# A change to a kernel

A Trainium2 kernel in raw Bass. Each change is traced through the code before it is run; then its result is given, and at the end why.

## The inputs

From the reference program:

~~~python
kernel_name = 'mk_adj_preln_d1_adj_r2_cb8bfc'
_drawn_inputs = setup_inputs
def setup_inputs(seed: int=0):
    np.random.seed(seed)
    _w = jnp.asarray
    def _rec_inputs():
        import jax
        import jax.numpy as jnp
        _gk = jax.random.key(seed)
        x = -0.0002928 + 1 * jax.random.normal(jax.random.fold_in(_gk, 1), (4096, 256), jnp.float32)
        _a = jax.random.bernoulli(jax.random.fold_in(_gk, 2), 0.000976562, (4096, 4096))
        adj = _a.astype(jnp.int32)
        return (x, adj)
    x, adj = _rec_inputs()
    def _L0_gnn_setup():
        import jax, jax.numpy as jnp
        import numpy as np
        N_X, N_NEIGH, D_IN, D_HID, D_OUT = (4096, 4096, 256, 32, 128)
        NEG_BIG = -9000000000000000.0
        key = jax.random.key(seed)
        ks = jax.random.split(key, 16)
        s_in = 1.0 / np.sqrt(D_IN)
        s_hid = 1.0 / np.sqrt(D_HID)
        return {'x': jax.random.normal(ks[0], (N_X, D_IN), jnp.float32), 'neigh': jax.random.normal(ks[1], (N_NEIGH, D_IN), jnp.float32), 'adj': jax.random.randint(ks[2], (N_X, N_NEIGH), 0, 2, jnp.int32), 'Wx1': jax.random.uniform(ks[3], (D_IN, D_HID), jnp.float32, -s_in, s_in), 'bx1': jnp.zeros((D_HID,), jnp.float32), 'Wx2': jax.random.uniform(ks[4], (D_HID, D_HID), jnp.float32, -s_hid, s_hid), 'bx2': jnp.zeros((D_HID,), jnp.float32), 'Wn1': jax.random.uniform(ks[5], (D_IN, D_HID), jnp.float32, -s_in, s_in), 'bn1': jnp.zeros((D_HID,), jnp.float32), 'Wn2': jax.random.uniform(ks[6], (D_HID, D_HID), jnp.float32, -s_hid, s_hid), 'bn2': jnp.zeros((D_HID,), jnp.float32), 'Wv': jax.random.uniform(ks[7], (D_IN, D_OUT), jnp.float32, -s_in, s_in), 'bv': jnp.zeros((D_OUT,), jnp.float32), 'Wfx': jax.random.uniform(ks[8], (D_IN, D_OUT), jnp.float32, -s_in, s_in), 'bfx': jnp.zeros((D_OUT,), jnp.float32)}
    _L0_gnn_all = _L0_gnn_setup()
    _L0_gnn_in = {k: v for k, v in _L0_gnn_all.items() if k in ('neigh', 'Wx1', 'bx1', 'Wx2', 'bx2', 'Wn1', 'bn1', 'Wn2', 'bn2', 'Wv', 'bv', 'Wfx', 'bfx')}
    del _L0_gnn_all
    return {'x': x, 'adj': adj, 'L0_gnn_neigh': _L0_gnn_in['neigh'], 'L0_gnn_Wx1': _L0_gnn_in['Wx1'], 'L0_gnn_bx1': _L0_gnn_in['bx1'], 'L0_gnn_Wx2': _L0_gnn_in['Wx2'], 'L0_gnn_bx2': _L0_gnn_in['bx2'], 'L0_gnn_Wn1': _L0_gnn_in['Wn1'], 'L0_gnn_bn1': _L0_gnn_in['bn1'], 'L0_gnn_Wn2': _L0_gnn_in['Wn2'], 'L0_gnn_bn2': _L0_gnn_in['bn2'], 'L0_gnn_Wv': _L0_gnn_in['Wv'], 'L0_gnn_bv': _L0_gnn_in['bv'], 'L0_gnn_Wfx': _L0_gnn_in['Wfx'], 'L0_gnn_bfx': _L0_gnn_in['bfx']}
def setup_inputs(seed=0):
    import zlib
    import numpy as np
    out = dict(_drawn_inputs(seed))
    spreads = {'L0_gnn_bx1': (0.0, 2.0),
     'L0_gnn_bx2': (0.0, 0.585),
     'L0_gnn_bn1': (0.0, 2.0),
     'L0_gnn_bn2': (0.0, 2.0),
     'L0_gnn_bv': (0.0, 0.1),
     'L0_gnn_bfx': (0.0, 0.1)}
    factors = {'L0_gnn_Wx1': 8.0, 'L0_gnn_Wx2': 8.0, 'L0_gnn_Wn1': 8.0, 'L0_gnn_Wn2': 8.0}
    for name, (base, spread) in spreads.items():
        noise = np.random.default_rng([zlib.crc32(name.encode()), seed]).standard_normal(out[name].shape)
        drawn = base * np.exp(spread * noise) if base else spread * noise
        out[name] = jnp.asarray(drawn.astype(out[name].dtype))
    for name, factor in factors.items():
        out[name] = (out[name] * factor).astype(out[name].dtype)
    return out
~~~

## The kernel

This version passes the check below. Parts that the changes do not touch are left out, as marked.

~~~python
import concourse.bass as bass
from concourse import mybir
from contextlib import ExitStack
def preln_gnn(nc, x, adj, neighT, wide, hidden, out):
    f32, bf16, f16, i32, u32 = (mybir.dt.float32, mybir.dt.bfloat16, mybir.dt.float16, mybir.dt.int32,
                                mybir.dt.uint32)
    ALU = mybir.AluOpType
    ACT = mybir.ActivationFunctionType
    AX = mybir.AxisListType
    P = 128
    N, D = x.shape
    M = adj.shape[1]
    KD = D // P
    R = 4
    G = N // (P * R)
    NT = N // P
    GW = P * R
    H = hidden.shape[0]
    DO = D // 2
    TW = DO + H
# ... lines 21 to 24 left out
    CELL = 512
# ... lines 26 to 29 left out
    RANKS = 16
    J = 3
    X = RANKS - J
    E = 7
    W = E * P // R
    CHUNKS = [(W * r // P, (W * (r + 1) - 1) // P + 1) for r in range(R)]
# ... lines 36 to 41 stand in the diff
    LP = WIN[-1] + W
    GAPS = [(WIN[r] + W, WIN[r + 1]) for r in range(R - 1)]
    PICK = [[WIN[r] - W * r + P * c for c in range(E)] for r in range(R)]
    EXPBITS = 0x7F800000
    ROWBASE = (127 + 9) * 512
    NONE = 8192
    PKX, PKS, PKR, PKQ = 0, X, X + 1, X + 2
    PKW = X + 2 + H
    assert N == M and KD == 2 and CELL * NK == M and NK == 8
    x_v = x.rearrange("(g p r) d -> g p r d", p=P, r=R)
    adj_v = adj.rearrange("(g p r) m -> g p r m", p=P, r=R)
    out_v = out.rearrange("(g p r) d -> g p r d", p=P, r=R)
    PARTS = [[(0, R // 2), (R // 2, R)]] * G
    ROOTS = [(0, 1), (1, 2), (2, 4), (4, 6), (6, 8)]
    ROOTS_BY = [next(n for n, (g0, g1) in enumerate(ROOTS) if g0 <= g < g1) + 1 for g in range(G)]
    PARTS_BY = [sum(len(PARTS[i]) for i in range(g + 1)) for g in range(G)]
    ctx = ExitStack()
    with ctx:
        def sb(name, shape, dt=f32):
            return ctx.enter_context(nc.sbuf_tensor(name, shape, dt))
        def sem(name):
            return ctx.enter_context(nc.semaphore(name))
        table = nc.dram_tensor("table", (M + 1, TW), f32).ap()
# ... lines 65 to 69 left out
        before = sb("before", [P, P], bf16)
# ... lines 71 to 100 left out
        xall = sb("xall", [P, NT, D])
# ... lines 102 to 108 left out
        pk = sb("pk", [P, NT, PKW + 1])
# ... lines 110 to 131 left out
        unmask = [sb(f"unmask{b}", [P, R, RANKS]) for b in range(2)]
        index = [sb(f"index{b}", [P, R, RANKS], u32) for b in range(2)]
# ... lines 134 to 139 left out
        pick = [pickall[:, b] for b in range(2)]
# ... lines 141 to 144 left out
        pickT = [pickT0[:],
                 taball[:].rearrange("p b r w -> p (b r w)")[:, 0:NP * P].rearrange("p (n w) -> p n w", n=NP)]
        got = [sb(f"got{b}", [P, E, PKW]) for b in range(2)]
        slot = [sb(f"slot{b}", [P, E, X]) for b in range(2)]
# ... lines 149 to 151 left out
        NCB = 3
        colsall = sb("colsall", [P, NCB, R * J + E, TW])
        cols = [colsall[:, b, 0:R * J].rearrange("p (r j) w -> p r j w", j=J) for b in range(NCB)]
        chunk = [colsall[:, b, R * J:] for b in range(NCB)]
        staged = colsall[:].rearrange("p b n w -> p (b n w)")[:, 0:NT * D].rearrange("p (g k w) -> p g k w", g=G, k=KD)
        prod = wide_all[:, 0:R * J * H].rearrange("p (r j h) -> p r j h", r=R, j=J)
        prodx = sb("prodx", [P, E, H])
        rawscore = sb("rawscore", [P, R, J])
        xscore = sb("xscore", [P, E])
        spread = sb("spread", [P, E, X])
        score = sb("score", [P, R, RANKS])
        leak = sb("leak", [P, R, RANKS])
        masked_s = leak
        smax = sb("smax", [P, R])
        prob = sb("prob", [P, R, RANKS])
        zsum = sb("zsum", [P, R])
        zinv = sb("zinv", [P, R])
        pnorm = sb("pnorm", [P, R, RANKS])
        backx = sb("backx", [P, E, X])
        xprob = sb("xprob", [P, E])
        bad = sb("bad", [P, 2, NT])
        badsum = sb("badsum", [P, 1])
        flag = sb("flag", [1, 1], i32)
# ... lines 175 to 179 left out
        V = spare[:, 0:MC * DO].rearrange("p (c d) -> p c d", d=DO)
        na = spare[:, MC * DO:MC * TW].rearrange("p (c h) -> p c h", h=H)
        negpart = [spare[:, MC * TW + 512 * k:MC * TW + 512 * (k + 1)] for k in range(2)]
        PT = [spare[:, MC * TW + 512 * (2 + k):MC * TW + 512 * (3 + k)] for k in range(2)]
        d_q = hgrp[:].rearrange("p r d -> p (r d)")[:, 0:R * (H + 1)].rearrange("p (r h) -> p r h", r=R)
        xag = rowsT[0][0:H + 1, 0, :]
        TAIL = MC * TW + 512 * 4
        xres = spare[:, TAIL:TAIL + R * DO].rearrange("p (r d) -> p r d", r=R)
        right = spare[:, TAIL + R * DO:TAIL + 2 * R * DO].rearrange("p (r d) -> p r d", r=R)
# ... lines 189 to 193 left out
        psS = [ctx.enter_context(nc.psum_tensor(f"psS{b}", [P, 512], f32)) for b in range(2)]
        psT2 = ctx.enter_context(nc.psum_tensor("psT2", [P, 1024], f32))
        psT = [psT2[:, 512 * k:512 * (k + 1)] for k in range(KD)]
        psW = ctx.enter_context(nc.psum_tensor("psW", [P, 1024], f32))
        psE = ctx.enter_context(nc.psum_tensor("psE", [P, 512], f32))
        psO = ctx.enter_context(nc.psum_tensor("psO", [P, 512], f32))
        psN = [psW[:], psT2[:]]
        psN_v = [t.rearrange("p (a w) -> p a w", a=2)[:, :, 0:2 * TW].rearrange("p a (b w) -> p a b w", b=2) for t in psN]
        psW_v = psN_v[0]
        psTx = psT[0][:, 0:P]
        psQ = psT[1][:, 0:R * (H + 1)]
        psStart = psE[:, 376:376 + R]
        psPick = psE[:, 0:E * PKW].rearrange("p (e w) -> p e w", e=E)
        psSpread = psO[:, 0:R * X].rearrange("p (r w) -> p r w", r=R)
        psBack = psO[:, 64:64 + E * X].rearrange("p (e w) -> p e w", e=E)
# ... lines 209 to 214 stand in the diff
        x_weights_loaded = sem("x_weights_loaded")
        NNW, NXW = 1, 3
        filled = sem("filled")
        consts_ready = sem("consts_ready")
# ... lines 219 to 238 left out
        h_ready = sem("h_ready")
# ... lines 240 to 270 left out
        got_ready = sem("got_ready")
        slot_ready = sem("slot_ready")
        slotx_ready = sem("slotx_ready")
        xsum_ready = sem("xsum_ready")
        xindex_ready = sem("xindex_ready")
        pickT_ready = sem("pickT_ready")
# ... lines 277 to 282 stand in the diff
        raw_ready = sem("raw_ready")
        xscore_ready = sem("xscore_ready")
        spread_ready = sem("spread_ready")
        spread_made = sem("spread_made")
        score_ready = sem("score_ready")
        leak_ready = sem("leak_ready")
        masked_ready = sem("masked_ready")
        smax_ready = sem("smax_ready")
        shifted = sem("shifted")
        exp_ready = sem("exp_ready")
        zsum_ready = sem("zsum_ready")
        zinv_ready = sem("zinv_ready")
        pnorm_ready = sem("pnorm_ready")
        back_made = sem("back_made")
        backx_ready = sem("backx_ready")
        xprob_ready = sem("xprob_ready")
        own_added = sem("own_added")
        xweighted = sem("xweighted")
        mixed = sem("mixed")
        result_ready = sem("result_ready")
        out_stored = sem("out_stored")
        check_step = sem("check_step")
        check_sum = sem("check_sum")
        flag_ready = sem("flag_ready")
# ... lines 307 to 329 left out
        def tiles(g):
            return slice(R * g, R * (g + 1))
        def groups(g0, g1):
            return slice(R * g0, R * g1)
        def exists(g):
            return 0 <= g < G
        block = ctx.enter_context(nc.Block())
        @block.sync
        def _(sp):
            def load_adj(t):
                if t >= NA:
                    sp.wait_ge(adj_read, t - NA + 1)
                sp.dma_start(adjt[t % NA][:], adj_v[t // R, :, t % R, :]).then_inc(adj_loaded[t % NA], 16)
            def load_x(g):
                sp.dma_start(xall[:, tiles(g), :], x_v[g]).then_inc(x_loaded[g], 16)
            sp.dma_start(wide_all[:, 0:KD * TW + TW], wide[0:P, 0:KD * TW + TW]).then_inc(n_weights_loaded, 16)
            for j in range(1, G, 2):
                sp.dma_start(staged[:, j], neighT[j]).then_inc(n_loaded[j], 16)
            def store(g):
                sp.wait_ge(result_ready, g + 1)
                sp.dma_start(out_v[g], xall[:, tiles(g), :]).then_inc(out_stored, 16)
# ... lines 351 to 353 left out
            sp.wait_ge(table_stored[5], 16)
            load_adj(2)
            load_x(1)
            for t in range(NA, NT):
                load_adj(t)
                if t in (R, R + 1, R + 2):
# ... lines 360 to 367 stand in the diff
                sp.dma_start(V, tab_r[:, :, 0:DO]).then_inc(d_table, 16)
                sp.dma_start(na, tab_r[:, :, DO:TW]).then_inc(d_table, 16)
                for r in range(2):
                    sp.dma_start(d_adjt[r], adj_v[0, :, r, :]).then_inc(d_adj[r], 16)
                def dense_loads(g, last):
                    sp.wait_ge(d_right, R * g + 1)
                    sp.dma_start(xres, x_v[g, :, :, DO:D]).then_inc(d_xres, 16)
                    for r in range(2, R):
                        sp.wait_ge(d_mask, R * g + r - 1)
                        sp.dma_start(d_adjt[r % 2], adj_v[g, :, r, :]).then_inc(d_adj[r % 2], 16)
                    for r in range(0 if last else 2):
                        sp.wait_ge(d_mask, R * g + r + 3)
                        sp.dma_start(d_adjt[r], adj_v[g + 1, :, r, :]).then_inc(d_adj[r], 16)
# ... lines 381 to 387 stand in the diff
            def fill(t, v):
                nc.gpsimd.memset(t, v).then_inc(filled, 1)
                nfilled[0] += 1
            def select(m, op, fill_, base, mult=1, step=-1, n=P):
                pool.wait_ge(filled, nfilled[0])
                nc.gpsimd.affine_select(out=m, in_=m, compare_op=op, fill=fill_, base=base,
                                        pattern=[[step, n]], channel_multiplier=mult).then_inc(filled, 1)
                nfilled[0] += 1
            def count_up(t, n, base, mult=0, step=1):
                nc.gpsimd.iota(t, pattern=[[step, n]], base=base, channel_multiplier=mult,
                               allow_small_or_imprecise_dtypes=True).then_inc(consts_ready, 1)
            def add_values(j):
                pool.wait_ge(tab_ready, j + 1)
                pool.wait_ge(vsum_added, j)
                nc.gpsimd.tensor_tensor(vsum, vsum, tab[j][:, :, 0:DO], ALU.add).then_inc(vsum_added, 1)
            def roots(n):
                g0, g1 = ROOTS[n]
                ts = groups(g0, g1)
                pool.wait_ge(var_ready, R * g1)
                nc.gpsimd.tensor_scalar(vareps[:, ts], meanvar[:, ts, 1], EPS, None, ALU.add).then_inc(vareps_ready, 1)
                pool.wait_ge(vareps_ready, n + 1)
                nc.gpsimd.tensor_tensor(rstd[:, ts], vareps[:, ts], halfneg[:, 0:R * (g1 - g0)], ALU.pow).then_inc(rstd_ready, 1)
            def gather(g):
                b = g % NCB
                def own(r):
                    for j in range(J):
                        nc.gpsimd.indirect_dma_start(cols[b][:, r, j, :], None, table[:, :],
                                                     bass.IndirectOffsetOnAxis(ap=index[g % 2][:, r, j:j + 1], axis=0),
                                                     bounds_check=bound, oob_is_err=False).then_inc(gathered[b], 16)
# ... lines 417 to 427 stand in the diff
                    if i == 1 and g in (0, 2, 4):
                        roots({0: 1, 2: 3, 4: 4}[g])
                    pool.wait_ge(index_ready, PARTS_BY[g] - len(PARTS[g]) + i + 1)
                    for r in range(r0, r1):
# ... lines 432 to 451 left out
            nc.gpsimd.iota(negslot[:], pattern=[[P, E], [-1, X]], base=0, channel_multiplier=0,
# ... lines 453 to 459 left out
            nc.gpsimd.memset(spare[:, NT * D:], 0.0).then_inc(consts_ready, 1)
            nc.gpsimd.iota(pk[:, :, PKR:PKR + 1].rearrange("p (a b) o -> p a (b o)", b=2), pattern=[[0, NT // 2], [-P, 2]],
# ... lines 462 to 474 left out
            bound = pool.to_reg(M)
# ... lines 476 to 478 left out
        def _(pe):
            def turn_x(g):
# ... lines 481 to 488 left out
                for k in range(KD):
                    for r in range(R):
                        last = nc.tensor.transpose(psT[k][:, r * P:(r + 1) * P], hgrp[:, r, k * P:(k + 1) * P], ident[:])
                last.then_inc(turned, 1)
            def wide_n(j):
# ... lines 494 to 496 left out
                for r in range(R):
                    for k in range(KD):
                        o = 512 * (r // 2) + TW * (r % 2)
                        last = nc.tensor.matmul(psN[j % 2][:, o:o + TW], staged[:, j, k, r * P:(r + 1) * P],
                                                wide_w["n"][:, k, :], start=k == 0, stop=k == KD - 1)
                last.then_inc(wide_made, 1)
            def wide_x(g):
# ... lines 504 to 509 left out
                for r in range(R):
# ... lines 511 to 514 left out
                    for k in range(KD):
                        last = nc.tensor.matmul(psW[:, o:o + TW], rowsT[g % 2][:, k, r * P:(r + 1) * P],
# ... lines 517 to 531 left out
            def search(t):
# ... lines 533 to 537 left out
                for k in range(NK):
                    last = nc.tensor.matmul(psS[b][:], bitdiag[:, k, :], bits[c][:, k * CELL:(k + 1) * CELL],
# ... lines 540 to 549 left out
            def pick_extra(g):
# ... lines 551 to 555 left out
                for r, c in PAIRS:
                    o = PICK[r][c]
                    last = nc.tensor.matmul(psPick[:, c, :], pick[g % 2][:, o:o + P], pk[:, R * g + r, 0:PKW],
                                            start=r == OF[c][0], stop=r == OF[c][-1])
                last.then_inc(picked, 1)
            def spread_scores(g):
                pe.wait_ge(spread_ready, g + 1)
                pe.wait_ge(pickT_ready, g + 1)
                if g > 0:
                    pe.wait_ge(result_ready, g)
                for r in range(R):
                    c0, c1 = CHUNKS[r]
                    for c in range(c0, c1):
                        last = nc.tensor.matmul(psSpread[:, r, :], pickT[g % 2][:, PAIRS.index((r, c)), :], spread[:, c, :],
                                                start=c == c0, stop=c == c1 - 1)
                last.then_inc(spread_made, 1)
            def give_back(g):
                pe.wait_ge(pnorm_ready, g + 1)
                for r, c in PAIRS:
                    o = PICK[r][c]
                    last = nc.tensor.matmul(psBack[:, c, :], pick[g % 2][:, o:o + P], pnorm[:, r, J:RANKS],
                                            start=r == OF[c][0], stop=r == OF[c][-1])
                last.then_inc(back_made, 1)
            def mix(g):
                b = g % NCB
                pe.wait_ge(xweighted, g + 1)
                pe.wait_ge(backx_ready, g + 1)
                for r in range(R):
                    c0, c1 = CHUNKS[r]
                    for c in range(c0, c1):
# ... lines 586 to 591 stand in the diff
            def warm_up(n):
                pe.wait_ge(qw_ready, 2 + R)
                for k in range(n):
                    nc.tensor.matmul(psO[:], identb[:], bitdiag[:, 0:4, :].rearrange("p k w -> p (k w)"), start=True, stop=True)
            def keep_warm(n):
                pe.wait_ge(cells_kept, SEG * NT)
                for k in range(n):
                    nc.tensor.matmul(psS[0][:], bitdiag[:, k % NK, :], bits[(NT - 1) % NB][:, 0:CELL], start=True, stop=True)
# ... lines 600 to 609 left out
            for r in range(R):
                last = nc.tensor.matmul(psMean, meanw[:], vsum[:, r, :], start=r == 0, stop=r == R - 1)
            last.then_inc(mean_made, 1)
# ... lines 613 to 628 left out
            for i in range(-1, G):
                f = i + 2
                if i == G - 2:
                    keep_warm(8)
                if i >= 0 and exists(i + 1):
                    place_extra(i + 1)
                if i == G - 2:
                    keep_warm(7)
                if exists(f):
                    search(R * f + 1)
                if i >= 0 and exists(i + 1):
                    pick_extra(i + 1)
# ... lines 641 to 658 stand in the diff
                if exists(i):
                    mix(i)
                if exists(f):
                    turn_tx(f)
                    make_q(f)
                if exists(f + 1):
                    search(R * (f + 1))
                    turn_x(f + 1)
# ... lines 667 to 673 stand in the diff
                        pe.wait_ge(d_naT_copied, q)
                    for c in range(4):
                        last = nc.tensor.transpose(dbank[q % 2][0:H, c * P:(c + 1) * P], na[:, 4 * q + c, :], ident[:])
                    last.then_inc(d_naT, 1)
                pe.wait_ge(d_naT_copied, Q + 1)
                with pe.Fori(0, G) as g:
                    pe.wait_ge(d_qcopied, g + 1)
                    pe.sem_inc(pe_gate, 1)
                    for r in range(R):
                        last = nc.tensor.transpose(dbank[5][0:H + 1, r * P:(r + 1) * P], d_q[:, r, :], ident[:])
                    last.then_inc(d_qturned, 1)
                    pe.wait_ge(d_xag, g + 1)
                    for r in range(R):
# ... lines 687 to 693 left out
                        def weights_T(u):
                            pe.wait_ge(d_pt[u % 2], (Q // 2) * t + u // 2 + 1)
                            for c in range(4):
                                last = nc.tensor.transpose(dbank[2 + u % 2][:, c * P:(c + 1) * P],
                                                           L[:, (4 * u + c) * P:(4 * u + c + 1) * P], ident[:])
                            last.then_inc(d_xpose, 1)
# ... lines 700 to 702 left out
                        for u in range(Q):
# ... lines 704 to 706 left out
                            for c in range(4):
                                last = nc.tensor.matmul(dbank[4][:, 0:DO], PT[u % 2][:, c * P:(c + 1) * P], V[:, 4 * u + c, :],
# ... lines 709 to 711 left out
        def _(act):
# ... lines 713 to 768 left out
            def extra_rows(g):
                b = g % 2
                act.wait_ge(got_ready, g + 1)
                if g >= 2:
                    act.wait_ge(mixed, g - 1)
# ... lines 774 to 776 left out
                for n, (r, c) in enumerate(PAIRS):
                    nc.scalar.activation(pickT[b][:, n, :], rowno[:, P * (r % 2):P * (r % 2 + 1)], ACT.Square,
                                         bias=got[b][:, c, PKR:PKR + 1]).then_inc(away_from, 1)
                act.wait_ge(away_from, NP * (g + 1))
                nc.scalar.activation(pickT[b], pickT[b], ACT.Relu, bias=1.0, scale=-1.0).then_inc(pickT_ready, 1)
            def exponentials(g):
                act.wait_ge(shifted, g + 1)
                nc.scalar.activation(prob[:], masked_s[:], ACT.Exp).then_inc(exp_ready, 1)
# ... lines 785 to 799 left out
            for i in range(-1, G):
                f = i + 2
                if exists(f):
                    copy_T(f)
                    read_adj(R * f + 2)
                if i >= 0 and exists(i + 1):
# ... lines 806 to 813 stand in the diff
                    normalise(f + 1)
                    read_adj(R * (f + 1))
                if exists(f):
                    tanh_hid(f)
                    copy_txT(f)
                if exists(f + 1):
                    read_adj(R * (f + 1) + 1)
# ... lines 821 to 827 stand in the diff
                    act.wait_ge(d_qturned, g)
                    nc.scalar.activation(d_q, pk[:, bass.ds(g * R, R), PKQ:PKW + 1], ACT.Copy).then_inc(d_qcopied, 1)
                    act.wait_ge(d_qturned, g + 1)
                    act.wait_ge(d_right, R * g + 1)
                    nc.scalar.activation(xag, dbank[5][0:H + 1, :], ACT.Copy).then_inc(d_xag, 1)
                    for r in range(R):
# ... lines 834 to 838 left out
                        act.wait_ge(d_nmax, t + 1)
                        act.wait_ge(d_rinv, t + 1)
                        nc.scalar.activation(L, L, ACT.Exp, bias=nmax[:], accum_out=rsum[:]).then_inc(d_exp, 1)
                        for u in range(0, Q, 2):
# ... lines 843 to 849 stand in the diff
        def _(dve):
            def table_rows(j):
                dve.wait_ge(wide_made, j + 1)
                if j == 0:
                    dve.wait_ge(n_weights_loaded, 16 * NNW)
                nc.vector.tensor_tensor(tab[j].rearrange("p (a c) w -> p a c w", a=2), psN_v[j % 2],
                                        bias_n.unsqueeze(1).unsqueeze(1).to_broadcast([P, 2, 2, TW]),
                                        ALU.add).then_inc(tab_ready, 1)
            def moments(g):
# ... lines 859 to 861 left out
                for r in range(R):
                    nc.vector.bn_stats(stats[:, r, :], xall[:, R * g + r, :]).then_inc(stats_ready, 1)
# ... lines 864 to 866 left out
            def shifts(g):
                dve.wait_ge(rstd_ready, ROOTS_BY[g])
                dve.wait_ge(var_ready, R * (g + 1))
                nc.vector.scalar_tensor_tensor(shift[:, tiles(g)], meanvar[:, tiles(g), 0], -1.0, rstd[:, tiles(g)],
                                               ALU.mult, ALU.mult).then_inc(shift_ready, 1)
            def left_half(g):
                dve.wait_ge(wide_made, G + g + 1)
                dve.wait_ge(h_ready, R * (g + 1))
                xl = xall[:, tiles(g), 0:DO].rearrange("p (a c) w -> p a c w", a=2)
                nc.vector.tensor_tensor(xl, psW_v[:, :, :, 0:DO], xl, ALU.add).then_inc(left_ready, 1)
            def keep_q(g):
                dve.wait_ge(q_made, g + 1)
                nc.vector.tensor_copy(pk[:, tiles(g), PKQ:PKW + 1], psQ.rearrange("p (r h) -> p r h", r=R)).then_inc(q_ready, 1)
# ... lines 880 to 887 left out
            def rank(g, part):
                r0, r1 = PARTS[g][part]
# ... lines 890 to 911 left out
            def decode(g, part):
                b = g % 2
                r0, r1 = PARTS[g][part]
                n, rs, ts = r1 - r0, slice(r0, r1), slice(R * g + r0, R * g + r1)
# ... lines 916 to 973 left out
            def own_products(g):
                b = g % NCB
                dve.wait_ge(gathered[b], 16 * R * J * (g // NCB + 1))
                nc.vector.tensor_tensor(prod, cols[b][:, :, :, DO:TW],
                                        pk[:, tiles(g), PKQ:PKW].unsqueeze(2).to_broadcast([P, R, J, H]),
                                        ALU.mult).then_inc(prod_ready, 1)
# ... lines 980 to 994 left out
            def softmax_in(g):
# ... lines 996 to 998 left out
                dve.wait_ge(score_ready, 2 * g + 2)
                nc.vector.scalar_tensor_tensor(leak[:], score[:], 0.01, score[:], ALU.mult, ALU.max).then_inc(leak_ready, 1)
                dve.wait_ge(leak_ready, g + 1)
                nc.vector.tensor_tensor(leak[:], leak[:], unmask[g % 2][:], ALU.add).then_inc(masked_ready, 1)
                dve.wait_ge(masked_ready, g + 1)
                nc.vector.tensor_reduce(smax[:], leak[:], AX.X, ALU.max).then_inc(smax_ready, 1)
                dve.wait_ge(smax_ready, g + 1)
                nc.vector.tensor_tensor(masked_s[:], leak[:], smax[:].unsqueeze(2).to_broadcast([P, R, RANKS]),
                                        ALU.subtract).then_inc(shifted, 1)
            def softmax_out(g):
                dve.wait_ge(exp_ready, g + 1)
                nc.vector.tensor_reduce(zsum[:], prob[:], AX.X, ALU.add).then_inc(zsum_ready, 1)
                dve.wait_ge(zsum_ready, g + 1)
                nc.vector.reciprocal(zinv[:], zsum[:]).then_inc(zinv_ready, 1)
                dve.wait_ge(zinv_ready, g + 1)
                nc.vector.tensor_tensor(pnorm[:], prob[:], zinv[:].unsqueeze(2).to_broadcast([P, R, RANKS]),
                                        ALU.mult).then_inc(pnorm_ready, 1)
            def own_sum(g, js):
                b = g % NCB
                dve.wait_ge(pnorm_ready, g + 1)
                dve.wait_ge(h_ready, R * (g + 1))
                for j in js:
                    for r in range(R):
                        if j > 0:
                            dve.wait_ge(own_added, R * (J * g + j - 1) + r + 1)
                        xr = xall[:, R * g + r, DO:D]
                        nc.vector.scalar_tensor_tensor(xr, cols[b][:, r, j, 0:DO], pnorm[:, r, j:j + 1], xr,
                                                       ALU.mult, ALU.add).then_inc(own_added, 1)
            def weigh_extra(g):
                b = g % NCB
                dve.wait_ge(back_made, g + 1)
                nc.vector.tensor_tensor(backx[:], psBack, slot[g % 2][:], ALU.mult).then_inc(backx_ready, 1)
                dve.wait_ge(backx_ready, g + 1)
                nc.vector.tensor_reduce(xprob[:], backx[:], AX.X, ALU.add).then_inc(xprob_ready, 1)
                dve.wait_ge(xprob_ready, g + 1)
# ... lines 1034 to 1039 stand in the diff
                dve.wait_ge(own_added, R * J * (g + 1))
                nc.vector.tensor_tensor(xr, psMix, xr, ALU.add).then_inc(result_ready, 1)
            def prepare():
                dve.wait_ge(qw_made, 1)
                dve.wait_ge(qw_ready, 1)
                for r in range(R):
                    nc.vector.tensor_copy(qw[r * H:(r + 1) * H, r, :], psPrep[r * H:(r + 1) * H, 0:H + 1]).then_inc(qw_ready, 1)
            def prepare_bias():
                dve.wait_ge(qw_made, 2)
                nc.vector.tensor_copy(qb[:], psPrep[0:1, 0:H + 1].unsqueeze(1).to_broadcast([1, R, H + 1])).then_inc(qw_ready, 1)
            def split_bias():
# ... lines 1051 to 1053 left out
                nc.vector.tensor_tensor(bias_rest[:, 0, :], bias_x[:], bias_part[:, 0, :], ALU.subtract).then_inc(bias_ready, 1)
# ... lines 1055 to 1057 left out
                nc.vector.tensor_tensor(bias_rest[:, 1, :], bias_rest[:, 0, :], bias_part[:, 1, :], ALU.subtract).then_inc(bias_ready, 1)
# ... lines 1059 to 1061 left out
                for i in range(3):
                    nc.vector.tensor_copy(bias_rows[32 * i:32 * i + 1, :, :],
                                          bias_part[32 * i:32 * i + 1, i, :].unsqueeze(1).to_broadcast([1, 2, TW])).then_inc(bias_ready, 1)
# ... lines 1065 to 1068 left out
            for k in range(NK):
                nc.vector.tensor_scalar(bitdiag[:, k, :], ident[:], float(CELL * 2 ** k), None,
                                        ALU.mult).then_inc(bitdiag_ready, 1)
# ... lines 1072 to 1083 left out
            nc.vector.tensor_copy(vmean[:, 0:DO], psMean).then_inc(vmean_copied, 1)
# ... lines 1085 to 1090 left out
            moments(1)
            cells(2)
            cells(3)
            shifts(1)
# ... lines 1095 to 1101 stand in the diff
                if exists(f):
                    cells(R * f)
                if i == -1:
                    moments(2)
                    moments(3)
                if exists(i):
                    own_scores(i)
                if exists(i + 1):
                    extra_index(i + 1)
                if exists(f):
                    cells(R * f + 1)
                if exists(i):
                    softmax_in(i)
                if exists(f):
                    rank(f, 0)
                if exists(i):
                    softmax_out(i)
# ... lines 1119 to 1125 stand in the diff
                    left_half(f)
# ... lines 1127 to 1136 stand in the diff
                    cells(R * f + 3)
                if exists(f):
                    rank(f, len(PARTS[f]) - 1)
                if exists(i):
                    result(i)
                if exists(f):
                    keep_q(f)
                    decode(f, len(PARTS[f]) - 1)
                if i == G - 2:
                    dve.wait_ge(adj_read, NT)
                    nc.vector.tensor_tensor(bad[:, 0, :], adjsum[:], count[:], ALU.not_equal).then_inc(check_step, 1)
# ... lines 1148 to 1153 stand in the diff
                dve.sem_inc(d_leaky, 2)
                dve.sem_inc(d_pt[1], 1)
                dve.sem_inc(d_right, 1)
                dve.sem_inc(d_rinv, 1)
# ... lines 1158 to 1161 left out
                with dve.Fori(0, G) as g:
                    for r in range(R):
                        t = R * g + r
                        dve.wait_ge(d_adj[r % 2], 32 * g + 16 * (r // 2) + 16)
                        nc.vector.tensor_scalar(masked, d_adjt[r % 2], 0.0, -BIG, ALU.is_le, ALU.mult).then_inc(d_mask, 1)
                        for q in range(Q):
                            dve.wait_ge(d_neg, Q * t + q + 1)
                            dve.sem_inc(dve_gate, 1)
                            nc.vector.tensor_tensor_reduce(out=L[:, q * 512:(q + 1) * 512], in0=dbank[q % 2],
                                                           in1=negpart[q % 2], scale=1.0, scalar=-3.0e38,
                                                           op0=ALU.add, op1=ALU.max,
                                                           accum_out=cmax[:, q:q + 1]).then_inc(d_leaky, 1)
                        dve.wait_ge(d_leaky, Q * (t + 1) + 2)
                        nc.vector.tensor_reduce(rmax[:], cmax[:], AX.X, ALU.max).then_inc(d_rmax, 1)
                        dve.wait_ge(d_rmax, t + 1)
                        nc.vector.tensor_scalar(nmax[:], rmax[:], -1.0, None, ALU.mult).then_inc(d_nmax, 1)
# ... lines 1178 to 1181 left out
                        nc.vector.reciprocal(rinv[:], rsum[:]).then_inc(d_rinv, 1)
# ... lines 1183 to 1187 left out
                        nc.vector.scalar_tensor_tensor(right[:, r, :], dbank[4][:, 0:DO], rinv[:], xres[:, r, :],
                                                       ALU.mult, ALU.add).then_inc(d_right, 1)
_WEIGHTS = ["Wx1", "bx1", "Wx2", "bx2", "Wn1", "bn1", "Wn2", "bn2", "Wv", "bv", "Wfx", "bfx"]
def kernel(**inputs):
# ... lines 1192 to 1198 left out
    P, R = 128, 4
    M, D = neigh.shape
    H = Wx1.shape[1]
# ... lines 1202 to 1217 left out
~~~

## The check

Each version is built for the chip and then run in the instruction-level simulator with its race detector on. The run must end, and the outputs must be finite and agree with the reference within bounds. A version can fail by a data race, a semaphore race, a deadlock, NaN or inf, wrong values, a read of memory that it has not written, or a refusal by the build. The simulator fills memory that was never written with NaN and refuses most reads of bytes that still belong to an earlier tile.

## Change 1, to the kernel above

~~~diff
--- before.py
+++ after.py
@@ -36,6 +36,10 @@
     OF = [[r for r in range(R) if CHUNKS[r][0] <= c < CHUNKS[r][1]] for c in range(E)]
     PAIRS = [(r, c) for c in range(E) for r in OF[c]]
     NP = len(PAIRS)
+    HALF = [range(0, R // 2), range(R // 2, R)]
+    HC = CHUNKS[R // 2 - 1][1]
+    HFROM = [0, E - HC]
+    assert CHUNKS[R // 2][0] == E - HC
     WIN = [0]
     for r in range(1, R):
         WIN.append(WIN[-1] + W + max(P * CHUNKS[r - 1][1] - W * r, W * r - P * CHUNKS[r][0]))
@@ -209,6 +213,8 @@
         psMix = psO[:].rearrange("p (r w) -> p r w", r=R)
         psMean = psE[0:1, 384:384 + DO]
         psCheck = psE[:, 380:381]
+        psSpreadL = psE[:, 0:R * X].rearrange("p (r w) -> p r w", r=R)
+        psBackL = [psE[:, 64 + HC * X * h:64 + HC * X * (h + 1)].rearrange("p (e w) -> p e w", e=HC) for h in range(2)]
         psPrep = psO[:, 300:300 + H + 1]
         dbank = [psS[0][:], psS[1][:], psT[0], psT[1], psO[:], psW[:, 0:512]]
         n_weights_loaded = sem("n_weights_loaded")
@@ -277,6 +283,7 @@
         away_from = sem("away_from")
         gathered = [sem(f"gathered{b}") for b in range(NCB)]
         xgathered = [sem(f"xgathered{b}") for b in range(NCB)]
+        xgathered_late = sem("xgathered_late")
         last_rows = sem("last_rows")
         prod_ready = sem("prod_ready")
         prodx_ready = sem("prodx_ready")
@@ -360,8 +367,12 @@
                     load_x(t - 2)
                 if t % R == 1 and t >= 2 * R and t // R + 3 < G:
                     load_x(t // R + 3)
-            for g in range(G):
+            for g in range(G - 1):
                 store(g)
+            for h in range(2):
+                sp.wait_ge(result_ready, G + h)
+                r0, r1 = HALF[h][0], HALF[h][-1] + 1
+                sp.dma_start(out_v[G - 1, :, r0:r1, :], xall[:, R * (G - 1) + r0:R * (G - 1) + r1, :]).then_inc(out_stored, 16)
             sp.wait_ge(flag_ready, 1)
             incomplete = sp.value_load(flag[0:1, 0:1], min_val=0, max_val=1)
             with sp.If(incomplete != 0):
@@ -381,7 +392,7 @@
                 with sp.Fori(0, G - 1) as g:
                     dense_loads(g, False)
                 dense_loads(G - 1, True)
-            sp.wait_ge(out_stored, 16 * G)
+            sp.wait_ge(out_stored, 16 * (G + 1))
         @block.gpsimd
         def _(pool):
             nfilled = [0]
@@ -417,11 +428,12 @@
                 def others():
                     pool.wait_ge(xindex_ready, g + 1)
                     for e in range(E):
-                        if g == G - 1 and e == E - 2:
+                        if g == G - 1 and e == HC - 2:
                             pool.sem_inc(last_rows, 1)
                         nc.gpsimd.indirect_dma_start(chunk[b][:, e, :], None, table[:, :],
                                                      bass.IndirectOffsetOnAxis(ap=xindex[:, e:e + 1], axis=0),
-                                                     bounds_check=bound, oob_is_err=False).then_inc(xgathered[b], 16)
+                                                     bounds_check=bound, oob_is_err=False
+                                                     ).then_inc(xgathered_late if g == G - 1 and e >= HC else xgathered[b], 16)
                 if g >= NCB:
                     pool.wait_ge(mixed, g - NCB + 1)
                 for i, (r0, r1) in enumerate(PARTS[g]):
@@ -586,6 +598,38 @@
                         last = nc.tensor.matmul(psMix[:, r, :], pickT[g % 2][:, PAIRS.index((r, c)), :], chunk[b][:, c, 0:DO],
                                                 start=c == c0, stop=c == c1 - 1)
                 last.then_inc(mixed, 1)
+            def spread_half(h):
+                g = G - 1
+                pe.wait_ge(spread_ready, G + h)
+                pe.wait_ge(pickT_ready, G)
+                pe.wait_ge(got_ready, G)
+                for r in HALF[h]:
+                    c0, c1 = CHUNKS[r]
+                    for c in range(c0, c1):
+                        last = nc.tensor.matmul(psSpreadL[:, r, :], pickT[g % 2][:, PAIRS.index((r, c)), :], spread[:, c, :],
+                                                start=c == c0, stop=c == c1 - 1)
+                last.then_inc(spread_made, 1)
+            def give_back_half(h):
+                g = G - 1
+                pe.wait_ge(pnorm_ready, G + h)
+                for c in range(HFROM[h], HFROM[h] + HC):
+                    of = [r for r in OF[c] if r in HALF[h]]
+                    for r in of:
+                        o = PICK[r][c]
+                        last = nc.tensor.matmul(psBackL[h][:, c - HFROM[h], :], pick[g % 2][:, o:o + P], pnorm[:, r, J:RANKS],
+                                                start=r == of[0], stop=r == of[-1])
+                last.then_inc(back_made, 1)
+            def mix_half(h):
+                g = G - 1
+                pe.wait_ge(xweighted, G + h)
+                pe.wait_ge(result_ready, G - 1)
+                for r in HALF[h]:
+                    c0, c1 = CHUNKS[r]
+                    for c in range(c0, c1):
+                        last = nc.tensor.matmul(psMix[:, r, :], pickT[g % 2][:, PAIRS.index((r, c)), :],
+                                                chunk[(g + 1 + h) % NCB][:, c - HFROM[h], 0:DO],
+                                                start=c == c0, stop=c == c1 - 1)
+                last.then_inc(mixed, 1)
             def check():
                 pe.wait_ge(check_step, 6)
                 nc.tensor.matmul(psCheck, onesf[:], badsum[:], start=True, stop=True).then_inc(check_sum, 1)
@@ -641,18 +685,28 @@
                 if i == G - 1:
                     pe.wait_ge(last_rows, 1)
                     keep_warm(12)
+                    spread_half(0)
+                    check()
+                    keep_warm(5)
+                    give_back_half(0)
+                    keep_warm(2)
+                    spread_half(1)
+                    mix_half(0)
+                    keep_warm(2)
+                    give_back_half(1)
+                    keep_warm(3)
+                    mix_half(1)
+                    break
                 if exists(i):
                     spread_scores(i)
-                if i == G - 1:
-                    check()
-                if i >= G - 2:
+                if i == G - 2:
                     keep_warm(7)
                 if exists(f):
                     search(R * f + 2)
                     wide_x(f)
                 if exists(i):
                     give_back(i)
-                if i >= G - 2:
+                if i == G - 2:
                     keep_warm(6)
                 if exists(f):
                     search(R * f + 3)
@@ -667,7 +721,7 @@
             pe.wait_ge(flag_ready, 1)
             incomplete = pe.value_load(flag[0:1, 0:1], min_val=0, max_val=1)
             with pe.If(incomplete != 0):
-                pe.wait_ge(result_ready, G)
+                pe.wait_ge(result_ready, G + 1)
                 pe.wait_ge(d_table, 32)
                 for q in range(Q):
                     if q >= 2:
@@ -806,8 +860,13 @@
                     keep_picked(i + 1)
                 if exists(i + 1):
                     extra_rows(i + 1)
-                if exists(i):
+                if exists(i) and i < G - 1:
                     exponentials(i)
+                if i == G - 1:
+                    for h in range(2):
+                        rs = slice(HALF[h][0], HALF[h][-1] + 1)
+                        act.wait_ge(shifted, G + h)
+                        nc.scalar.activation(prob[:, rs], masked_s[:, rs], ACT.Exp).then_inc(exp_ready, 1)
                 if exists(f):
                     read_adj(R * f + 3)
                 if exists(f + 1):
@@ -821,7 +880,7 @@
             act.wait_ge(flag_ready, 1)
             incomplete = act.value_load(flag[0:1, 0:1], min_val=0, max_val=1)
             with act.If(incomplete != 0):
-                act.wait_ge(result_ready, G)
+                act.wait_ge(result_ready, G + 1)
                 act.sem_inc(d_pt[0], 1)
                 act.sem_inc(d_stored, 16)
                 with act.Fori(0, G) as g:
@@ -843,7 +902,7 @@
                             act.wait_ge(d_xpose, Q * t + u + 1)
                             nc.scalar.activation(PT[0], dbank[2], ACT.Copy).then_inc(d_pt[0], 1)
                     act.wait_ge(d_right, R * (g + 1) + 1)
-                    act.wait_ge(out_stored, 16 * G)
+                    act.wait_ge(out_stored, 16 * (G + 1))
                     act.dma_start(out_v[g, :, :, DO:D], right).then_inc(d_stored, 16)
                 act.wait_ge(d_stored, 16 * (G + 1))
         @block.vector
@@ -1034,6 +1093,91 @@
                 theirs = chunk[b][:, :, 0:DO]
                 nc.vector.tensor_tensor(theirs, theirs, xprob[:].unsqueeze(2).to_broadcast([P, E, DO]),
                                         ALU.mult).then_inc(xweighted, 1)
+            def own_half():
+                g = G - 1
+                own_products(g)
+                dve.wait_ge(prod_ready, g + 1)
+                nc.vector.tensor_reduce(rawscore[:], prod, AX.X, ALU.add).then_inc(raw_ready, 1)
+                dve.wait_ge(raw_ready, g + 1)
+                nc.vector.tensor_tensor(score[:, :, 0:J], rawscore[:], pk[:, tiles(g), PKW:PKW + 1].to_broadcast([P, R, J]),
+                                        ALU.add).then_inc(score_ready, 1)
+            def scores_half(h):
+                g = G - 1
+                b = g % NCB
+                cs = slice(0, HC) if h == 0 else slice(HC, E)
+                if h == 0:
+                    dve.wait_ge(xgathered[b], 16 * (E * (g // NCB) + HC))
+                else:
+                    dve.wait_ge(xgathered_late, 16 * (E - HC))
+                nc.vector.tensor_tensor(prodx[:, cs], chunk[b][:, cs, DO:TW], got[g % 2][:, cs, PKQ:PKW], ALU.mult).then_inc(prodx_ready, 1)
+                dve.wait_ge(prodx_ready, G + h)
+                nc.vector.tensor_reduce(xscore[:, cs], prodx[:, cs], AX.X, ALU.add).then_inc(xscore_ready, 1)
+                dve.wait_ge(xscore_ready, G + h)
+                nc.vector.tensor_tensor(spread[:, cs], slot[g % 2][:, cs], xscore[:, cs].unsqueeze(2).to_broadcast([P, cs.stop - cs.start, X]),
+                                        ALU.mult).then_inc(spread_ready, 1)
+            def softmax_in_half(h):
+                g = G - 1
+                n = len(HALF[h])
+                rs = slice(HALF[h][0], HALF[h][0] + n)
+                ts = slice(R * g + HALF[h][0], R * g + HALF[h][0] + n)
+                dve.wait_ge(spread_made, G + h)
+                nc.vector.tensor_tensor(score[:, rs, J:RANKS], psSpreadL[:, rs], pk[:, ts, PKW:PKW + 1].to_broadcast([P, n, X]),
+                                        ALU.add).then_inc(score_ready, 1)
+                dve.wait_ge(score_ready, 2 * G + h)
+                nc.vector.scalar_tensor_tensor(leak[:, rs], score[:, rs], 0.01, score[:, rs], ALU.mult, ALU.max).then_inc(leak_ready, 1)
+                dve.wait_ge(leak_ready, G + h)
+                nc.vector.tensor_tensor(leak[:, rs], leak[:, rs], unmask[g % 2][:, rs], ALU.add).then_inc(masked_ready, 1)
+                dve.wait_ge(masked_ready, G + h)
+                nc.vector.tensor_reduce(smax[:, rs], leak[:, rs], AX.X, ALU.max).then_inc(smax_ready, 1)
+                dve.wait_ge(smax_ready, G + h)
+                nc.vector.tensor_tensor(masked_s[:, rs], leak[:, rs], smax[:, rs].unsqueeze(2).to_broadcast([P, n, RANKS]),
+                                        ALU.subtract).then_inc(shifted, 1)
+            def softmax_out_half(h):
+                n = len(HALF[h])
+                rs = slice(HALF[h][0], HALF[h][0] + n)
+                dve.wait_ge(exp_ready, G + h)
+                nc.vector.tensor_reduce(zsum[:, rs], prob[:, rs], AX.X, ALU.add).then_inc(zsum_ready, 1)
+                dve.wait_ge(zsum_ready, G + h)
+                nc.vector.reciprocal(zinv[:, rs], zsum[:, rs]).then_inc(zinv_ready, 1)
+                dve.wait_ge(zinv_ready, G + h)
+                nc.vector.tensor_tensor(pnorm[:, rs], prob[:, rs], zinv[:, rs].unsqueeze(2).to_broadcast([P, n, RANKS]),
+                                        ALU.mult).then_inc(pnorm_ready, 1)
+            half_sums = [(0, 0), (0, 1), (0, 2), (1, 0), (1, 1), (1, 2)]
+            assert J == 3
+            def sums_by(h, j):
+                return R * J * (G - 1) + sum(len(HALF[k]) for k, _ in half_sums[:half_sums.index((h, j))])
+            def own_sum_half(h, js):
+                g = G - 1
+                b = g % NCB
+                dve.wait_ge(pnorm_ready, G + h)
+                dve.wait_ge(h_ready, R * G)
+                for j in js:
+                    for n, r in enumerate(HALF[h]):
+                        if j > 0:
+                            dve.wait_ge(own_added, sums_by(h, j - 1) + n + 1)
+                        xr = xall[:, R * g + r, DO:D]
+                        nc.vector.scalar_tensor_tensor(xr, cols[b][:, r, j, 0:DO], pnorm[:, r, j:j + 1], xr,
+                                                       ALU.mult, ALU.add).then_inc(own_added, 1)
+            def weigh_half(h):
+                g = G - 1
+                b = g % NCB
+                cs = slice(HFROM[h], HFROM[h] + HC)
+                dve.wait_ge(back_made, G + h)
+                if h == 1:
+                    dve.wait_ge(xweighted, G)
+                nc.vector.tensor_tensor(backx[:, cs], psBackL[h], slot[g % 2][:, cs], ALU.mult).then_inc(backx_ready, 1)
+                dve.wait_ge(backx_ready, G + h)
+                nc.vector.tensor_reduce(xprob[:, cs], backx[:, cs], AX.X, ALU.add).then_inc(xprob_ready, 1)
+                dve.wait_ge(xprob_ready, G + h)
+                nc.vector.tensor_tensor(chunk[(g + 1 + h) % NCB][:, 0:HC, 0:DO], chunk[b][:, cs, 0:DO],
+                                        xprob[:, cs].unsqueeze(2).to_broadcast([P, HC, DO]), ALU.mult).then_inc(xweighted, 1)
+            def result_half(h):
+                g = G - 1
+                r0, n = HALF[h][0], len(HALF[h])
+                dve.wait_ge(mixed, G + h)
+                dve.wait_ge(own_added, sums_by(h, J - 1) + n)
+                xr = xall[:, R * g + r0:R * g + r0 + n, DO:D]
+                nc.vector.tensor_tensor(xr, psMix[:, r0:r0 + n], xr, ALU.add).then_inc(result_ready, 1)
             def result(g):
                 dve.wait_ge(mixed, g + 1)
                 xr = xall[:, tiles(g), DO:D]
@@ -1095,7 +1239,7 @@
             rank(0, 1)
             keep_q(0)
             decode(0, 1)
-            for i in range(-1, G):
+            for i in range(-1, G - 1):
                 f = i + 2
                 if exists(i + 1):
                     extra_places(i + 1)
@@ -1119,7 +1263,7 @@
                 if exists(f):
                     decode(f, 0)
                 if exists(i):
-                    own_sum(i, range(J if i < G - 1 else J - 1))
+                    own_sum(i, range(J))
                 if exists(i + 3):
                     shifts(i + 3)
                 if exists(f):
@@ -1127,10 +1271,6 @@
                     cells(R * f + 2)
                 if exists(i):
                     weigh_extra(i)
-                if i == G - 1:
-                    own_sum(i, [J - 1])
-                    dve.wait_ge(check_sum, 1)
-                    nc.vector.tensor_scalar(flag[:], psCheck[0:1, :], 0.0, None, ALU.is_gt).then_inc(flag_ready, 1)
                 if exists(i + 5):
                     moments(i + 5)
                 if exists(f):
@@ -1148,6 +1288,23 @@
                     nc.vector.tensor_scalar(bad[:, 1, :], ends[:], float(W), None, ALU.is_gt).then_inc(check_step, 1)
                     dve.wait_ge(check_step, 4)
                     nc.vector.tensor_reduce(badsum[:], bad[:], AX.XY, ALU.add).then_inc(check_step, 2)
+            own_half()
+            scores_half(0)
+            softmax_in_half(0)
+            softmax_out_half(0)
+            own_sum_half(0, range(J - 1))
+            scores_half(1)
+            weigh_half(0)
+            softmax_in_half(1)
+            own_sum_half(0, [J - 1])
+            softmax_out_half(1)
+            result_half(0)
+            own_sum_half(1, range(J - 1))
+            weigh_half(1)
+            own_sum_half(1, [J - 1])
+            dve.wait_ge(check_sum, 1)
+            nc.vector.tensor_scalar(flag[:], psCheck[0:1, :], 0.0, None, ALU.is_gt).then_inc(flag_ready, 1)
+            result_half(1)
             dve.wait_ge(flag_ready, 1)
             incomplete = dve.value_load(flag[0:1, 0:1], min_val=0, max_val=1)
             with dve.If(incomplete != 0):
~~~

### Trace

1. Hunks in order.
 - Constants `HALF`, `HC`, `HFROM`, and an assert.
 - New PSUM views `psSpreadL`, `psBackL`, both inside `psE`.
 - New semaphore `xgathered_late`.
 - SP: the last group is stored in two halves; `out_stored` total becomes 16*(G+1).
 - Pool: `last_rows` fires earlier; the late chunks of the last group signal `xgathered_late`.
 - PE: `spread_half`, `give_back_half`, `mix_half`, and a new tail at `i == G - 1` ending in `break`. PE and ACT dense branches wait `result_ready, G + 1`.
 - ACT: two half exponentials; the `out_stored` wait is raised.
 - DVE: half versions of scores, softmax, sums, weights and result; the loop ends at G-2; the flag moves to the tail.

2. Constants. G = 8, W = 224, CHUNKS = (0,2), (1,4), (3,6), (5,7). HC = 4, HFROM = [0, 3], and the assert holds as 3 == 3. OF = [0], [0,1], [1], [1,2], [2], [2,3], [3]. Every chunk 0..3 has a row of half 0 and every chunk 3..6 a row of half 1, so each `psBackL` column is started and written.

3. PSUM bytes. PKW = 13+2+32 = 47, so `psPick` is columns 0:329 of `psE`. `psSpreadL` is 0:52, `psBackL` is 64:116 and 116:168, `psCheck` is 380. The new views overlay `psPick`; `spread_half` waits `got_ready, G`, after its last copy. The columns are disjoint from each other. Groups in the bank open and close one after another on PE, so a later `start` clears bits of finished groups only, and data survive.

4. Gathers. For g = 7, b = 1, earlier users are g = 1 and 4. The wait 16*(7*2+4) = 288 is every increment `xgathered[1]` ever receives, and 48 is every increment of `xgathered_late`. The Trainium skill warns that a partial count on a shared DMA semaphore proves nothing; here both counts are full. Chunk 3 (e = 3) is in the early set, which half 0 needs.

5. Counters. Taking one increment per earlier group, `spread_ready`, `shifted`, `exp_ready`, `pnorm_ready`, `back_made` and `xweighted` enter the tail at 7 and reach 8 and 9. `score_ready` enters at 14; `own_half` makes 15, half 0 makes 16 = 2G, half 1 makes 17. `own_added` enters at 84; half 0 ends at 84+6 = 90, which `sums_by(0,2)+2` gives, and half 1 ends at 96. `out_stored` is 7*16 + 32 = 144 = 16*9. `scores_half` has no wait for `got` or `slot`; the gather count is downstream of `xindex_ready` for this group. The producers of `slot` are in left-out lines.

6. Does the tail deadlock? PE needs, in order: `spread_ready` 8, `pnorm_ready` 8, `spread_ready` 9, `xweighted` 8, `pnorm_ready` 9, `xweighted` 9. DVE emits them in exactly that order. Its own waits (`spread_made` 8, `back_made` 8, `spread_made` 9, `mixed` 8, `back_made` 9, `check_sum`, `mixed` 9) each follow a PE step already enabled. There is no cycle. ACT gives `exp_ready` after each `shifted`.

7. Reused chunk buffers. `weigh_half` writes `chunk[2]` for h = 0 and `chunk[0]` for h = 1. Their last readers were `mix(5)` and `mix(6)`; `result(5)` and `result(6)` waited for `mixed` 6 and 7 on DVE earlier. No gather for g = 8 exists. `mix_half` reads index `c - HFROM[h]`, 0..3 in both halves. Chunk 3 is weighted separately for each half, and `pickT` of (1,3) and (2,3) selects its own rows. `backx[:, 3]` and `xprob[:, 3]` are overwritten only after `xweighted, G`. This closes.

8. SBUF halves. `prob`, `leak`, `pnorm` and `spread` are written in slices disjoint from those read by the other half. `spread[:, 3]` is written once, in half 0, and read in both. The first half's store reads rows 0:2 of `xall`, while DVE goes on to rows 2:4.

9. `psO`. `mix_half(0)` waits `result_ready, G - 1`, so the old readers are done. `result_half(0)` reads rows 0:2 of the bank; `mix_half(1)` writes rows 2:4 only after `xweighted` 9, which DVE emits behind `result_half(0)`. In order, and by bank too.

10. `psE` by bank. Are PE writes kept apart from DVE reads there? The Trainium skill's PSUM page says that two engines on one bank and quadrant collide even at disjoint columns, and that the guard must be by bank. First place: `spread_half(0)` increments `spread_made`, and PE goes straight to `check()`, whose only wait is `check_step, 6`, met in the i = G-2 trip. It writes `psCheck` in `psE` while `softmax_in_half(0)`, released by `spread_made` 8, reads `psSpreadL`. Before the change the spread lived in `psO`, so `check()` had `psE` to itself.

11. Second place: `scores_half(1)` increments `spread_ready` to 9. The next DVE work is `weigh_half(0)`, which waits `back_made, G` and reads `psBackL[0]` in `psE`. PE, past `give_back_half(0)` and `keep_warm(2)`, waits only `spread_ready, G + h` = 9 (plus old counts) in `spread_half(1)`, then writes `psSpreadL[:, 2:4]` in the same bank over all 128 partitions. Could something order these? `spread_half` waits on neither `backx_ready` nor `xweighted`; the old `mix` did wait `backx_ready`. The read is released by `back_made` 8 and the write by `spread_ready` 9, so once the late rows arrive last, both start together.

12. Third check: `give_back_half(1)` waits `pnorm_ready` 9, after the half-1 score read and, through `xweighted, G` in PE order, after the `psBackL[0]` read. That place is ordered. The flag's read of `psCheck` comes when PE is writing `psO`. This closes.

13. Ranking. Counters, values and order close, and no byte is shared unordered. What remains is the bank: `check()` against `softmax_in_half(0)`, met first, and `spread_half(1)` against `weigh_half(0)`, with the wider window. Both are PE writes unordered with DVE reads in one bank and quadrant. The forecast is a PSUM bank conflict; its weakness is that the columns differ, so a detector that looks only at bytes would let it through.

Verdict before the run: it fails with a data race (chance of passing: 45 in 100).

### Result

The version failed with a data race.

~~~text
PsumBankConflict: PSUM bank conflict (core 0): DVE READ(psE) and the earlier PE WRITE(psE) both use PSUM bank 6, partitions 0-31, and nothing orders them: the earlier instruction is PE instruction #893 and engine DVE is only synchronized with PE instructions through #892.
Prior Instruction I-1652 :  PE Matmult wait:S[check_step]>=6 out=[dt.float32@psE_set+380:[[512, 128], [1, 1]]] in=[dt.float32@badsum_set:[[1, 128], [1, 1]], dt.float32@onesf_set:[[128, 128], [1, 128]]] start_tensor_calc=True stop_tensor_calc=True tile_size=(128, 128) tile_position=(0, 0)  update:S[check_sum]++1
Current Instruction I-4707 : DVE TensorTensor wait:S[spread_made]>=8 out=[dt.float32@score_set+3:[[64, 128], [16, 2], [1, 13]]] in=[dt.float32@psE_set:[[512, 128], [1, 26]], dt.float32@pk_set+1391:[[1536, 128], [48, 2], [0, 13]]] op=AluOpType.add  update:S[score_ready]++1
~~~

## Trying a fix

Step 10 found the reported pair: PE #893 is `check()` writing `psE` column 380, and the DVE read is `softmax_in_half(0)`, released by `spread_made` 8 from an earlier PE instruction. Step 11's `spread_half(1)` against `weigh_half(0)` is the same slip. Both need order by bank, not column.

~~~diff
--- before.py
+++ after.py
@@ -604,4 +604,7 @@
                 pe.wait_ge(pickT_ready, G)
                 pe.wait_ge(got_ready, G)
+                pe.wait_ge(backx_ready, G - 1 + h)
+                if h == 0:
+                    check()
                 for r in HALF[h]:
                     c0, c1 = CHUNKS[r]
@@ -687,5 +690,4 @@
                     keep_warm(12)
                     spread_half(0)
-                    check()
                     keep_warm(5)
                     give_back_half(0)
~~~

`check()` now runs behind the waits of `spread_half(0)` and before the increment that releases the score read. `backx_ready` 8 puts the `psBackL[0]` read before `spread_half(1)`; `back_made` 8 is already issued by then, so no cycle arises. Later `start` flags clear bits but keep column 380, and its flag read follows `back_made` 9. The remaining risk is a second fault in left-out producers of `got` or `slot`, or in the new halves. Chance of passing: 83 in 100.

The patched version passed the check.

The run confirms that the patched order satisfies the check; it was not run on a chip. The patch cures the reported fault: `check()` now writes before the increment that releases the score read. It gives up the overlap of `check()` with `softmax_in_half(0)`, and that of `spread_half(1)` with the first multiply of `weigh_half(0)`. No run reported that second pair or tested its `backx_ready` wait alone, so that wait is not proven. At `h == 0` the wait for 7 is met by an earlier group.

## Why change 1 failed

The deciding rule, stated by the Trainium skill's PSUM page and enforced by the message, is that guards go by bank × quadrant, not by address. Before the change, `psSpread` lay in `psO`, a different bank from `psCheck`.

A chip would be exposed too: the skill measured a TensorE write overlapping a VectorE read in one bank and quadrant, at disjoint columns as well, as `PSUM_COLLISION` with mostly wrong reads. Whether these two instructions overlap in time on a chip is not run.

The trace in hindsight. Step 10 decided it. The result settles the closing doubt of step 13: between two engines in PSUM the detector goes by bank and quadrant, not bytes.

Step 8 is false where it lists `spread` among buffers "written in slices disjoint from those read by the other half": half 0 writes `spread[:, 0:4]`, and half 1 reads index 3 of it. The step's own next sentence says so, and `spread_ready` orders it.

Step 11's second fault follows from the code but was not reported. The patched version orders it with the wait on `backx_ready`. Step 5 left the producers of `slot` open, as those lines are left out; the patched version passed without a wait added for them.

To carry over. When PSUM views are moved into a shared bank, list for each access the accesses of other engines to the same bank and quadrant, before it and after it. Require a semaphore order between the two, direct or through other instructions, even at disjoint columns.
